# A change to a kernel

A Trainium2 kernel in raw Bass. Each change is traced through the code before it is run; then its result is given, and at the end why.

## The inputs

From the reference program:

~~~python
kernel_name = 'mk_xattn_ffn_d2_seqx_r8_96eee0'
~~~

The reference program's inputs, by name, type and shape:

~~~text
x: float32 [8, 256, 128]
ctx_1024: float32 [8, 256, 128]
itok_BxS_8_8191: int32 [8, 256]
itok_BxS2_1_8191: int32 [8, 256]
mask_BxSxS2_if1: int32 [8, 256, 256]
L0_xattn_wq_w: float32 [128, 128]
L0_xattn_wq_b: float32 [128]
L0_xattn_wk_w: float32 [128, 128]
L0_xattn_wk_b: float32 [128]
L0_xattn_wv_w: float32 [128, 128]
L0_xattn_wv_b: float32 [128]
L0_xattn_wo_w: float32 [128, 128]
L0_xattn_wo_b: float32 [128]
L0_ffn_Wg: float32 [128, 8]
L0_ffn_bg: float32 [8]
L0_ffn_W1: float32 [8, 128, 512]
L0_ffn_b1: float32 [8, 512]
L0_ffn_W2: float32 [8, 512, 128]
L0_ffn_b2: float32 [8, 128]
L1_xattn_W_q: float32 [128, 128]
L1_xattn_W_k: float32 [128, 128]
L1_xattn_W_v: float32 [128, 128]
L1_xattn_W_o: float32 [128, 128]
L1_ffn_W_fc: float32 [512, 128]
L1_ffn_W_proj: float32 [128, 512]
~~~

## The kernel

This version passes the check below. Parts that the changes do not touch are left out, as marked.

~~~python
from contextlib import ExitStack
import numpy as np
import concourse.bass as bass
from concourse import mybir
F32 = mybir.dt.float32
F16 = mybir.dt.float16
BF16 = mybir.dt.bfloat16
I32 = mybir.dt.int32
U32 = mybir.dt.uint32
ALU = mybir.AluOpType
ACT = mybir.ActivationFunctionType
AX = mybir.AxisListType
P = 128
B, S, D, H = 8, 256, 128, 16
DH = D // H
QT = S // P
NT = B * QT
HG = 4
NG = H // HG
# ... lines 20 to 28 left out
MROW = 64.0
WS = 64.0
XT_BUFS, X_BUFS, H_BUFS, HF_BUFS, Y_BUFS = 4, 3, 4, 3, 3
PARTS = 3
KB = 32
KS = KB // 4
NBUF = 3
MASKED = -1e30
def constants():
    eye = np.eye(P, dtype=np.float32)
    before = np.triu(np.ones((P, P), np.float32), 1)
    rows = np.zeros((P, 2), np.float32)
    for r in range(P):
        rows[r, 0] = MROW if r % 4 == 3 and r % KB // 4 < PARTS else 0.0
        rows[r, 1] = MROW if r < KB and PARTS <= r % KS < 2 * PARTS else 0.0
# ... lines 44 to 51 left out
    return {"c_eye": eye, "c_before": before, "c_rows": rows, "c_slope": slope_col,
            "c_route": route}
def layer(index, sem):
    names = ["ctx_loaded", "norm_own", "xvar", "xrstd", "xn_ready", "xnT_done", "xnT_copied",
             "q_done", "q_copied", "k_done", "k_copied", "v_done", "v_copied", "q_hi", "q_lo",
             "k_hi", "k_lo", "k_rep", "q_tile", "p1_done", "max_done", "m_parts", "own",
             "mT_done", "mT_copied", "m_rows", "p2_done", "exp_done", "pv_done", "o_copied", "ot_done",
             "ot_norm", "o_rc", "aT_done", "aT_copied", "op_done", "x_added"]
    ly = {n: sem(f"L{index}_{n}") for n in names}
    ly.update(index=index, bias=index == 0, position=index == 1)
    if ly["position"]:
        ly["k_pos"] = sem(f"L{index}_k_pos")
        ly["ot_sum"] = sem(f"L{index}_ot_sum")
    else:
        ly["x_biased"] = sem(f"L{index}_x_biased")
    return ly
def build(nc, t, out):
    with ExitStack() as ctx:
        def sb(name, shape, dt=F32):
            return ctx.enter_context(nc.sbuf_tensor(name, shape, dt))
        def psum(name, shape, dt=F32):
            return ctx.enter_context(nc.psum_tensor(name, shape, dt))
        def sem(name):
            return ctx.enter_context(nc.semaphore(name))
        X = sb("X", [P, NT + QT, D])
        eye = sb("eye", [P, P])
        eye16 = sb("eye16", [P, P], F16)
        rows = sb("rows", [P, 2])
        W = {}
        for L in range(2):
            for n in "qkvo":
                W[n, L] = sb(f"w{n}{L}", [P, D])
        qkb = sb("qkb", [P, 2])
        qkbs = sb("qkbs", [P, 2])
        vb = sb("vb", [P, D])
        ob = sb("ob", [P, D])
        ctxT = [sb(f"ctxT{i}", [P, S]) for i in range(2)]
        xn = [sb(f"xn{i}", [P, QT, D]) for i in range(2)]
        st6 = sb("st6", [P, QT, 6])
        mv = sb("mv", [P, QT, 2])
        ve = sb("ve", [P, QT])
# ... lines 93 to 98 stand in the diff
        q_lo = [sb(f"q_lo{i}", [P, S], F16) for i in range(2)]
        k_hi, k_lo = sb("k_hi", [P, S], F16), sb("k_lo", [P, S], F16)
        Qt = [sb(f"Qt{i}", [P, NG, S], F16) for i in range(NBUF)]
        Kt = [sb(f"Kt{i}", [P, NG, S], F16) for i in range(NBUF)]
        q_const = sb("q_const", [KB, NG, S], F16)
        Vt = [sb(f"Vt{i}", [P, QT, H, 32]) for i in range(2)]
        nm = [sb(f"nm{i}", [P, 2, QT, HG, 2]) for i in range(2)]
        mr = sb("mr", [P, QT, 8])
        mparts = [sb(f"mparts{i}", [P, 2, QT, HG, KS, 2], F16) for i in range(2)]
        mT = [sb(f"mT{i}", [2 * KB, S], F16) for i in range(2)]
        Pt = [sb(f"Pt{i}", [P, HG, QT * S]) for i in range(NG)]
        Osb = [sb(f"Osb{i}", [P, NG, S]) for i in range(2)]
        rc = sb("rc", [P, QT, H])
        rsum = sb("rsum", [P, QT, H])
        attn = sb("attn", [P, QT, D])
        aT = sb("aT", [P, S])
        S1 = [psum(f"S1_{i}", [P, QT, S]) for i in range(2)]
        S2 = [psum(f"S2_{i}", [P, 2, QT, S]) for i in range(2)]
        M = [psum(f"M{i}", [P, 512]) for i in range(2)]
        M16 = [m[:, :].bitcast(F16) for m in M]
        O_BANK = (1, 0, 1, 1)
        pos_i = sb("pos_i", [P, S], I32)
        pos_f = sb("pos_f", [P, S])
        slope = sb("slope", [P, 1])
        pos_r = sb("pos_r", [P, S])
        pos_parts = sb("pos_parts", [P, KS, S], F16)
        mask_bias = sb("mask_bias", [P, NT, S], BF16)
        eye_bf = sb("eye_bf", [P, P], BF16)
        mask_min = sb("mask_min", [P, 1])
        mask_hit = sb("mask_hit", [P, 1])
        mask_any = sb("mask_any", [P, 1], I32)
        mk = {n: sem(f"mask_{n}") for n in ("raw", "own", "count", "any")}
        ly = [layer(0, sem), layer(1, sem)]
        loaded, loaded_x, loaded_late, pos_stored = sem("loaded"), sem("loaded_x"), sem("loaded_late"), sem("pos_stored")
# ... lines 133 to 140 stand in the diff
        b1c = sb("b1c", [P, HC, NE])
        braw = sb("braw", [P, NE * D // P])
        brest = sb("brest", [P, NE * D // P])
        bparts = sb("bparts", [P, PARTS, NE * D // P], F16)
        b2rows = sb("b2rows", [P, NE * D], F16)
        ones16 = sb("ones16", [P, P], F16)
        wg = sb("wg", [P, NE])
        bg = sb("bg", [P, NE])
        xn2 = Pt[2][:, :, :].rearrange("p i (t d) -> p (i t) d", d=D)
        before = sb("before", [P, P])
        ones32 = sb("ones32", [P, P])
        route_c = sb("route_c", [P, 3, P])
        logit = sb("logit", [P, NT, NE])
        top = sb("top", [P, NT])
        onehot = sb("onehot", [P, NT, NE])
        t1 = sb("t1", [P, NT, NE])
        t2 = sb("t2", [P, NT, NE])
        first = sb("first", [P, NT])
        gate = sb("gate", [P, NT])
        gsum = sb("gsum", [P, NT])
        tot = sb("tot", [P, NE, NT])
        cum = sb("cum", [P, NE, NT])
        rbase = sb("rbase", [P, NE, NT])
        cnt_i = sb("cnt_i", [P, NE], I32)
        cnt_s = sb("cnt_s", [P, NE], I32)
# ... lines 166 to 173 left out
        zero = sb("zero", [P, D])
# ... lines 175 to 187 left out
        moe = {n: sem(f"moe_{n}") for n in (
# ... lines 189 to 191 left out
        moe["xt"] = [sem(f"moe_xt{i}") for i in range(XT_BUFS)]
        moe["stored"] = [sem(f"moe_stored{i}") for i in range(Y_BUFS)]
# ... lines 194 to 203 left out
        ff = {n: sem(f"ff_{n}") for n in ("norm_own", "var", "rstd", "xn", "xT", "xTc", "h", "relu", "sq", "y",
                                          "yc", "mem", "above", "spike", "count", "out", "stored0", "stored1")}
        block = ctx.enter_context(nc.Block())
# ... lines 207 to 211 left out
        def exists(s, d):
            return s is None or 0 <= s + d < B
        def attention_on_tensor(pe, ly, masked, ffn=None):
            def rows_of(h):
                return slice(KB * (h % HG), KB * (h % HG) + KB)
            def p1(b, h, q):
                mm = pe.matmul(S1[h % 2][:, q, :], Qt[b % NBUF][rows_of(h), h // HG, q * P:(q + 1) * P],
                               Kt[b % NBUF][rows_of(h), h // HG, :], start=True, stop=not masked)
                if masked:
                    mm = pe.matmul(S1[h % 2][:, q, :], eye_bf[:, :], mask_bias[:, b * QT + q, :], start=False, stop=True)
                return mm
            def p2(b, pair, hh, k):
                h = 2 * (pair ^ 1) + hh
                mm = pe.matmul(S2[pair % 2][:, hh, k, :], Kt[b % NBUF][rows_of(h), h // HG, k * P:(k + 1) * P],
                               Qt[b % NBUF][rows_of(h), h // HG, :], start=True, stop=not masked)
                for q in range(QT if masked else 0):
                    mm = pe.matmul(S2[pair % 2][:, hh, k, q * P:(q + 1) * P],
                                   mask_bias[:, b * QT + q, k * P:(k + 1) * P], eye_bf[:, :],
                                   start=False, stop=q == QT - 1)
                return mm
            def scores(b, i, nxt, cur):
                for hh in range(2):
                    h = 2 * i + hh
                    if nxt:
                        if h == 0:
                            pe.wait_ge(ly["q_tile"], 64 * (b + 2))
                            pe.wait_ge(ly["k_rep"], 48 * (b + 2))
# ... lines 239 to 256 left out
            def pv(b, par, g):
# ... lines 258 to 260 left out
                for k in range(QT):
                    for i in range(HG):
                        mm = pe.matmul(M[O_BANK[g]][32 * i:32 * i + 32, 0:S], Vt[par][:, k, HG * g + i, :],
                                       Pt[g][:, i, k * S:(k + 1) * S], start=(k == 0), stop=(k == QT - 1))
                mm.then_inc(ly["pv_done"], 1)
            def m_turn(b, par, half, bank):
                pe.wait_ge(ly["m_parts"], 2 * b + half + 1)
                for q in range(QT):
                    mm = pe.transpose(M16[bank][0:2 * KB, q * P:(q + 1) * P],
                                      mparts[par][:, half, q, :, :, :].rearrange("p i k g -> p (i k g)"), eye16[:, :])
                mm.then_inc(ly["mT_done"], 1)
            def slot_fn(b, par, s):
                new, nxt, cur, old, older = (exists(s, d) for d in (2, 1, 0, -1, -2))
                par1 = 1 - par
                if s == -1 and ly["bias"]:
# ... lines 276 to 286 left out
                if new:
# ... lines 288 to 298 left out
                    for q in range(QT):
                        mm = pe.transpose(M[0][:, q * P:(q + 1) * P], xn[par][:, q, :], eye[:, :])
# ... lines 301 to 333 left out
                def o_turn(q):
                    for g in range(NG):
                        mm = pe.transpose(M[1][:, g * P:(g + 1) * P], Osb[par1][:, g, q * P:(q + 1) * P], eye[:, :])
# ... lines 337 to 340 left out
                gate = s == B and ly["bias"]
# ... lines 342 to 362 left out
                if old:
                    pe.wait_ge(ly["ot_norm"], 2 * b)
                    for q in range(QT):
                        mm = pe.transpose(M[1][:, q * P:(q + 1) * P], attn[:, q, :], eye[:, :])
# ... lines 367 to 373 left out
                        pe.wait_ge(ly["o_copied"], 4 * b + 2)
                    else:
                        pe.wait_ge(ly["x_added"], b - 1)
                    for q in range(QT):
                        mm = pe.matmul(M[0][:, q * D:(q + 1) * D], aT[:, q * P:(q + 1) * P], W["o", ly["index"]][:, :],
                                       start=True, stop=True)
                    mm.then_inc(ly["op_done"], 1)
                if cur:
                    if old:
                        pe.wait_ge(ly["aT_copied"], b)
                    else:
                        pe.wait_ge(ly["o_copied"], 4 * b + 1)
                    pv(b, par, 2)
            slots_loop(pe, slot_fn)
        def first_keys_on_tensor(pe, ly):
            pe.wait_ge(ly["ctx_loaded"], 16)
            pe.matmul(M[0][:, 0:S], W["k", ly["index"]][:, :], ctxT[0][:, :], start=True, stop=True).then_inc(ly["k_done"], 1)
        def keys_on_scalar(act, ly, b, nxt):
            act.wait_ge(ly["k_done"], b + 3)
            if nxt:
                act.wait_ge(ly["k_lo"], b + 2)
            act.activation(kf[:, :], M[0][:, 0:S], ACT.Identity, bias=qkbs[:, 1:2] if ly["bias"] else 0.0,
                           scale=QK).then_inc(ly["k_copied"], 1)
            act.wait_ge(ly["k_copied"], b + 3)
# ... lines 398 to 403 stand in the diff
                act.activation(Osb[par][:, g, :], M[O_BANK[g]][:, 0:S], ACT.Copy).then_inc(ly["o_copied"], 1)
            def slot_fn(b, par, s):
                new, nxt, cur, old, older = (exists(s, d) for d in (2, 1, 0, -1, -2))
                def exp(i):
                    if not cur:
                        return
                    if i % 2 == 0 and old:
                        act.wait_ge(ly["pv_done"], 4 * b - 3 + i // 2)
                    act.wait_ge(ly["p2_done"], 8 * b + i + 1)
                    j = 1 - i % 2
                    act.activation(Pt[i // 2][:, 2 * j:2 * j + 2, :].rearrange("p a n -> p (a n)"),
                                   S2[i % 2][:, :, :, :].rearrange("p a k n -> p (a k n)"), ACT.Exp,
                                   scale=1.0 / SC).then_inc(ly["exp_done"], 1)
                def m_copy(bb, half, bank):
                    act.wait_ge(ly["mT_done"], 2 * bb + half + 1)
                    if bb > 0:
                        act.wait_ge(ly["m_rows"], 16 * (2 * bb + half - 1))
                    act.activation(mT[half][:, :], M16[bank][0:2 * KB, 0:S], ACT.Copy).then_inc(ly["mT_copied"], 1)
                exp(0)
                if cur:
                    m_copy(b, 1, 1)
                if new:
                    act.wait_ge(ly["xnT_done"], b + 3)
                    if nxt:
                        act.wait_ge(ly["q_done"], b + 2)
                    act.activation(xnT[:, :], M[0][:, 0:S], ACT.Copy).then_inc(ly["xnT_copied"], 1)
                exp(1)
                if old:
                    o_copy(b - 1, 1 - par, 3)
                if ffn and s == B:
                    ffn_start(ffn, -2)
                if new:
                    act.wait_ge(ly["q_done"], b + 3)
                    if nxt:
                        act.wait_ge(ly["q_lo"], b + 2)
                    act.activation(qf[:, :], M[0][:, 0:S], ACT.Identity, bias=qkbs[:, 0:1] if ly["bias"] else 0.0,
                                   scale=QK / float(np.sqrt(DH))).then_inc(ly["q_copied"], 1)
                    act.wait_ge(ly["q_copied"], b + 3)
# ... lines 442 to 447 stand in the diff
                exp(3)
                if cur:
                    if older:
                        act.wait_ge(ly["ot_done"], 2 * b - 2)
                    o_copy(b, par, 0)
                exp(4)
                if ffn and s == B - 1:
                    ffn_start(ffn, -3)
                if nxt:
                    m_copy(b + 1, 0, 0)
                exp(5)
                if cur:
                    o_copy(b, par, 1)
                exp(6)
                gate = s == B and ly["bias"]
                if gate:
                    gate_copies(act, 0, 4)
                if old:
                    act.wait_ge(ly["aT_done"], b)
                    if older:
                        act.wait_ge(ly["op_done"], b - 1)
                    act.activation(aT[:, :], M[1][:, 0:S], ACT.Copy).then_inc(ly["aT_copied"], 1)
                if gate:
                    gate_copies(act, 4, GATE_AHEAD)
                exp(7)
                if cur:
                    o_copy(b, par, 2)
            slots_loop(act, slot_fn)
        def carrier_on_vector(v):
            v.tensor_copy(carried_v[:, :], mhalf[:, 0:QT])
        def norm_stats(v, b, own, var):
            for q in range(QT):
                i = v.bn_stats(st6[:, q, :], X[:, b * QT + q, :])
            i.then_inc(own, 1)
            v.wait_ge(own, 2 * b + 1)
            carrier_on_vector(v)
            for q in range(QT):
                i = v.bn_aggr(mv[:, q, :], st6[:, q, :])
            i.then_inc(own, 1)
            v.wait_ge(own, 2 * b + 2)
            v.tensor_scalar(ve[:, :], mv[:, :, 1], EPS, None, ALU.add).then_inc(var, 1)
        def norm_apply(v, b, dst, rst, done):
            v.wait_ge(rst, b + 1)
            for q in range(QT):
                i = v.tensor_scalar(dst[:, q, :], X[:, b * QT + q, :], mv[:, q, 0:1], rstd[:, q:q + 1],
                                    ALU.subtract, ALU.mult)
            i.then_inc(done, 1)
# ... lines 495 to 500 stand in the diff
                v.tensor_reduce(nm[par][:, h // 8, :, h % HG, h // HG % 2], S1[h % 2][:, :, :], AX.X, ALU.max, negate=True)\
                 .then_inc(ly["max_done"], 1)
            def parts(b, par, half):
                own = nm[par][:, half, :, :, :].rearrange("p q i g -> p (q i) g")
                part = [mparts[par][:, half, :, :, c, :].rearrange("p q i g -> p (q i) g") for c in range(PARTS)]
                rest = mr[:, :, :].rearrange("p q (i g) -> p (q i) g", i=HG)
                base = 6 * b + 3 * half
                v.wait_ge(ly["max_done"], 16 * b + 8 * half + 8)
                if not (isinstance(b, int) and b < 2):
                    v.wait_ge(ly["mT_done"], 2 * b - 3 + half)
                v.tensor_scalar(part[0], own, 1.0 / MROW, None, ALU.mult).then_inc(ly["own"], 1)
                v.wait_ge(ly["own"], base + 1)
                v.scalar_tensor_tensor(rest, own, 1.0 / MROW, part[0], ALU.mult, ALU.subtract).then_inc(ly["own"], 1)
                v.wait_ge(ly["own"], base + 2)
                v.tensor_copy(part[1], rest).then_inc(ly["own"], 1)
                v.wait_ge(ly["own"], base + 3)
                v.tensor_tensor(part[2], rest, part[1], ALU.subtract).then_inc(ly["m_parts"], 1)
            def o_norm(b, q):
                ot = M[1][:, :].rearrange("p (h r) -> p h r", r=32)
                v.wait_ge(ly["ot_done"], 2 * b + q + 1)
                if ly["position"]:
                    v.tensor_scalar(rsum[:, q, :], ot[:, :, DH], 1.0, None, ALU.add).then_inc(ly["ot_sum"], 1)
                    v.wait_ge(ly["ot_sum"], 2 * b + q + 1)
                    v.reciprocal(rc[:, q, :], rsum[:, q, :]).then_inc(ly["o_rc"], 1)
                else:
                    v.reciprocal(rc[:, q, :], ot[:, :, DH]).then_inc(ly["o_rc"], 1)
                v.wait_ge(ly["o_rc"], 2 * b + q + 1)
                if q == 0 and not (isinstance(b, int) and b == 0):
                    v.wait_ge(ly["aT_done"], b)
                v.tensor_tensor(attn[:, q, :].rearrange("p (h d) -> p h d", d=DH), ot[:, :, 0:DH],
                                rc[:, q, :].unsqueeze(2).to_broadcast([P, H, DH]), ALU.mult).then_inc(ly["ot_norm"], 1)
            def slot_fn(b, par, s):
                nxt, cur, old = (exists(s, d) for d in (1, 0, -1))
                ahead = s is None or s <= 5
                def r(i):
                    if nxt:
                        reduce(b + 1, 1 - par, 2 * i)
                        reduce(b + 1, 1 - par, 2 * i + 1)
                if cur:
                    parts(b, par, 1)
                r(0)
                if s == -1 and ly["bias"]:
                    v.wait_ge(loaded_x, 16 * N_LOADS_X)
                gathering = ly["position"] and s == -1
                if s == -2 and ly["position"]:
                    v.wait_ge(moe["gathered1"], 16 * QT)
# ... lines 547 to 558 stand in the diff
                    v.wait_ge(ly["v_done"], b + 2)
                    if old:
                        v.wait_ge(ly["pv_done"], 4 * b)
                    src = M[0][:, 0:S].rearrange("p (k h d) -> p k h d", k=QT, h=H)
                    dst = Vt[1 - par]
                    if ly["bias"]:
                        for k in range(QT):
                            i = v.tensor_tensor(dst[:, k, :, 0:DH], src[:, k], vb[:, :].rearrange("p (h d) -> p h d", d=DH),
                                                ALU.add)
                    else:
                        i = v.tensor_copy(dst[:, :, :, 0:DH], src)
                    i.then_inc(ly["v_copied"], 1)
                r(4)
                if gathering:
                    v.wait_ge(moe["gathered"], 16 * (NT - 2 * QT))
                    add_experts(v, 2 * QT, NT)
                    norm_stats(v, b + 3, ly["norm_own"], ly["xvar"])
                if ffn and s == B - 1:
                    ffn_start(ffn, -3)
                if s == B - 1 and ly["bias"]:
                    gate_stats(v, 0, GATE_AHEAD * QT)
                    gate_variances(v, 0, GATE_AHEAD * QT)
                if s == B and ly["bias"]:
                    v.wait_ge(ly["pv_done"], NG * B - 1)
                    gate_norms(v, 0, GATE_AHEAD)
# ... lines 584 to 591 left out
                if old and ly["bias"]:
                    for q in range(QT):
                        i = v.tensor_tensor(X[:, (b - 1) * QT + q, :], X[:, (b - 1) * QT + q, :], ob[:, :], ALU.add)
# ... lines 595 to 599 left out
                if old:
                    v.wait_ge(ly["op_done"], b)
                    if ly["bias"]:
                        v.wait_ge(ly["x_biased"], b)
                    for q in range(QT):
                        x = X[:, (b - 1) * QT + q, :]
                        i = v.tensor_tensor(x, M[0][:, q * D:(q + 1) * D], x, ALU.add)
                    i.then_inc(ly["x_added"], 1)
            slots_loop(v, slot_fn)
        def key_rests_on_gpsimd(pool, ly, b, nxt):
            if nxt:
                pool.wait_ge(ly["k_rep"], 48 * (b + 2))
            pool.wait_ge(ly["k_hi"], b + 3)
            pool.tensor_tensor(k_lo[:, :], kf[:, :], k_hi[:, :], ALU.subtract).then_inc(ly["k_lo"], 1)
        def attention_on_gpsimd(pool, ly):
            def slot_fn(b, par, s):
                new, nxt, cur = (exists(s, d) for d in (2, 1, 0))
                gathering = ly["position"] and s == -1
                if (s is None or s <= 5) and not gathering:
# ... lines 619 to 622 left out
                    key_rests_on_gpsimd(pool, ly, -2, False)
                if not new:
                    return
                if cur:
                    pool.wait_ge(ly["q_tile"], 64 * (b + 1))
                pool.wait_ge(ly["q_hi"], b + 3)
                pool.tensor_tensor(q_lo[par][:, :], qf[:, :], q_hi[par][:, :], ALU.subtract).then_inc(ly["q_lo"], 1)
                if keys_ahead(ly, s) and ly["position"]:
                    gather(pool, 2 * QT + 3, NT)
                    return
                if not keys_ahead(ly, s):
                    key_rests_on_gpsimd(pool, ly, b, nxt)
                if gathering:
                    norm_root(pool, b + 3, ly["xvar"], ly["xrstd"])
            slots_loop(pool, slot_fn)
        def load_weights(sp, n):
            sp.dma_start(w_ff[:, W_CHUNK * n:W_CHUNK * n + W_CHUNK, :], t["w"][:, W_CHUNK * n:W_CHUNK * n + W_CHUNK, :]) \
              .then_inc(moe["weights"], 16)
        def context_on_sync(sp, ly, b, par):
            sp.dma_start(ctxT[par][:, :], t["ctxT"][:, b + 2, :]).then_inc(ly["ctx_loaded"], 16)
        def keys_on_sync(sp, ly, b, nxt):
            sp.wait_ge(ly["k_lo"], b + 3)
            if nxt:
                sp.wait_ge(ly["k_rep"], 48 * (b + 2))
            if b >= 1:
# ... lines 648 to 654 stand in the diff
                else:
                    sp.wait_ge(pos_stored, 16)
                sp.dma_start(tile[3:P:4, :, :], pos_dram[b + 2, :, :, :].rearrange("(g i) k n -> (i k) g n", i=HG)) \
                  .then_inc(ly["k_pos"], 16)
        def attention_on_sync(sp, ly, late):
            def rows_of_maximum(b, half):
                sp.wait_ge(ly["mT_copied"], 2 * b + half + 1)
                if 2 * b + half:
                    sp.wait_ge(ly["m_rows"], 16 * (2 * b + half))
                sp.dma_start(Qt[b % NBUF][3:P:4, 2 * half:2 * half + 2, :], mT[half][:, :]).then_inc(ly["m_rows"], 16)
            def slot_fn(b, par, s):
                new, nxt, cur = (exists(s, d) for d in (2, 1, 0))
# ... lines 667 to 695 stand in the diff
            v.wait_ge(ly[0]["x_added"], end // QT)
            for i in range(start, end):
                ii = v.bn_stats(st_all[:, i, :], X[:, i, :])
            ii.then_inc(moe["norm_own"], 1)
        def gate_variances(v, start, end):
            n = 2 if start else 0
            v.wait_ge(moe["norm_own"], n + 1)
            for i in range(start, end):
                ii = v.bn_aggr(mv_all[:, i, :], st_all[:, i, :])
            ii.then_inc(moe["norm_own"], 1)
            v.wait_ge(moe["norm_own"], n + 2)
            v.tensor_scalar(ve_all[:, start:end], mv_all[:, start:end, 1], EPS, None, ALU.add).then_inc(moe["var"], 1)
        def gate_norms(v, start, end):
            v.wait_ge(moe["rstd"], 2 if start else 1)
            for b in range(start, end):
                for i in range(b * QT, b * QT + QT):
                    ii = v.tensor_scalar(xn2[:, i, :], X[:, i, :], mv_all[:, i, 0:1], rstd_all[:, i:i + 1],
                                         ALU.subtract, ALU.mult)
                ii.then_inc(moe["xn"], 1)
        def gate_on_vector(v):
            gate_stats(v, GATE_AHEAD * QT, NT)
            gate_variances(v, GATE_AHEAD * QT, NT)
            gate_norms(v, GATE_AHEAD, B)
            v.wait_ge(loaded_late, 16 * N_LATE)
            v.wait_ge(moe["gm"], B)
            v.tensor_tensor(logit[:, :, :], S1[0][:, 0, 0:NT * NE].rearrange("p (t e) -> p t e", e=NE),
                            bg[:, :].unsqueeze(1).to_broadcast([P, NT, NE]), ALU.add).then_inc(moe["logit"], 1)
        def gate_on_gpsimd(pool):
            for n, ts in enumerate((slice(0, GATE_AHEAD * QT), slice(GATE_AHEAD * QT, NT))):
                pool.wait_ge(moe["var"], n + 1)
                pool.tensor_tensor(rstd_all[:, ts], ve_all[:, ts], mhalf[:, ts], ALU.pow).then_inc(moe["rstd"], 1)
        def gate_bank(b):
            return S2[b % 2][:, 0, :, 0:P]
        def gate_products(pe, start, end):
            if start == 0:
                pe.wait_ge(loaded_late, 16 * N_LATE)
                pe.wait_ge(ly[0]["max_done"], H * B)
            for b in range(start, end):
                if b < B:
# ... lines 735 to 737 left out
                    for q in range(QT):
                        mm = pe.transpose(gate_bank(b)[:, q, :], xn2[:, b * QT + q, :], eye[:, :])
# ... lines 740 to 761 left out
        def gate_on_scalar(act):
            gate_copies(act, GATE_AHEAD, B)
            act.wait_ge(moe["r"], 5)
            act.activation(t2[:, :, :].rearrange("p t e -> p (t e)"), t1[:, :, :].rearrange("p t e -> p (t e)"),
                           ACT.Exp).then_inc(moe["exp"], 1)
        def route_on_vector(v):
# ... lines 768 to 775 left out
            step(v.tensor_reduce(top[:, :], logit[:, :, :], AX.X, ALU.max))
            step(v.tensor_tensor(t1[:, :, :], logit[:, :, :], top[:, :].unsqueeze(2).to_broadcast(te), ALU.is_equal))
            step(v.tensor_tensor(t2[:, :, :], t1[:, :, :], num, ALU.mult))
            step(v.tensor_reduce(first[:, :], t2[:, :, :], AX.X, ALU.min))
# ... lines 780 to 783 left out
            step(v.tensor_tensor_scan(cum[:, :, :].rearrange("p e t -> p (e t)"), route_c[:, 1, :],
                                      tot[:, :, :].rearrange("p e t -> p (e t)"), 0.0, ALU.mult, ALU.add))
            step(v.tensor_scalar(cnt_i[:, :], cum[:, :, NT - 1], float(P - 1), None, ALU.add))
            step(v.tensor_scalar(cnt_s[:, :], cnt_i[:, :], 7, None, ALU.arith_shift_right))
            step(v.tensor_copy(ntile[:, :], cnt_s[:, :]))
            step(v.tensor_tensor_scan(tend[:, :], ones32[:, 0:NE], ntile[:, :], 0.0, ALU.mult, ALU.add))
            step(v.tensor_tensor(tstart[:, :], tend[:, :], ntile[:, :], ALU.subtract))
            step(v.tensor_tensor(rbase[:, :, :], cum[:, :, :], tot[:, :, :], ALU.subtract))
            step(v.scalar_tensor_tensor(rbase[:, :, :], tstart[:, :].unsqueeze(2).to_broadcast([P, NE, NT]), float(P),
                                        rbase[:, :, :], ALU.mult, ALU.add))
            step(v.tensor_tensor(cum[:, :, :], M[0][:, 0:P].rearrange("p (t e) -> p e t", e=NE), rbase[:, :, :], ALU.add))
            step(v.tensor_tensor(cum[:, :, :], cum[:, :, :], onehot[:, :, :].rearrange("p t e -> p e t"), ALU.mult))
            step(v.tensor_reduce(slotf[:, :], cum[:, :, :].rearrange("p e t -> p t e"), AX.X, ALU.add))
# ... lines 797 to 800 left out
            step(v.tensor_reduce(expf[:, :], cmp[:, :, :], AX.X, ALU.add))
            v.tensor_scalar(expert[:, :], expf[:, :], float(NE - 1), None, ALU.min).then_inc(moe["slots"], 1)
            v.wait_ge(moe["exp"], 1)
            step(v.tensor_reduce(gsum[:, :], t2[:, :, :], AX.X, ALU.add))
            v.reciprocal(gate[:, :], gsum[:, :]).then_inc(moe["gate"], 1)
        def biases_on_vector(v):
# ... lines 807 to 818 left out
            v.tensor_scalar(pos_r[:, :], pos_f[:, :], slope[:, 0:1], SC / MROW, ALU.mult, ALU.mult).then_inc(parts_made, 1)
            v.wait_ge(parts_made, 4)
            v.tensor_copy(pos_parts[:, PARTS, :], pos_r[:, :]).then_inc(parts_made, 1)
            v.wait_ge(parts_made, 5)
            v.tensor_tensor(pos_r[:, :], pos_r[:, :], pos_parts[:, PARTS, :], ALU.subtract).then_inc(parts_made, 1)
            v.wait_ge(parts_made, 6)
            v.tensor_copy(pos_parts[:, PARTS + 1, :], pos_r[:, :]).then_inc(parts_made, 1)
            v.wait_ge(parts_made, 7)
            v.tensor_tensor(pos_parts[:, PARTS + 2, :], pos_r[:, :], pos_parts[:, PARTS + 1, :], ALU.subtract).then_inc(parts_made, 1)
# ... lines 828 to 833 left out
        def mask_on_vector(v):
# ... lines 835 to 839 left out
            v.tensor_reduce(mask_min[:, :], mask_bias[:, :, :].rearrange("p t n -> p (t n)"), AX.X, ALU.min).then_inc(mk["own"], 1)
# ... lines 841 to 893 left out
        def experts_on_tensor(pe):
            pe.wait_ge(moe["slots"], 2)
            pe.wait_ge(moe["weights"], 16 * B)
            pe.wait_ge(moe["brows"], 16 * PARTS)
# ... lines 898 to 901 left out
            def experts_of(j, n):
                _, values = nc.values_load_multi_w_load_instructions(
                    expert[0:1, j:j + n], engines=[mybir.EngineType.PE], min_val=0, max_val=NE - 1,
                    skip_runtime_bounds_check_because="a tile's expert is a count of experts, clamped to the last")
# ... lines 906 to 915 left out
            def turn(j):
# ... lines 917 to 921 left out
                pe.transpose(M[j % 2][:, 0:P], xt[j % XT_BUFS][:, :], eye[:, :]).then_inc(moe["tT"], 1)
# ... lines 923 to 931 left out
            def slot_fn(s):
                if s >= 1 and (s - 1) % 4 == 0 and is_tile(s - 1):
                    for n, e in enumerate(experts_of(s - 1, min(4, SLOT_TILES - s + 1))):
# ... lines 935 to 942 left out
        def experts_on_scalar(act):
            keys_on_scalar(act, ly[1], -2, False)
            act.wait_ge(moe["slots"], 2)
            for j in range(SLOT_TILES):
# ... lines 947 to 950 left out
                for c in range(HC):
                    i = act.activation(hf[j % HF_BUFS][:, c * P:(c + 1) * P],
                                       S2[j % H_BUFS // 2][:, j % 2, c // 2, (c % 2) * P:(c % 2 + 1) * P],
                                       ACT.Silu, bias=b1c[:, c, bass.ds(e, 1)])
# ... lines 955 to 981 left out
        def add_experts(v, start, end):
            for i in range(start, end):
                ii = v.scalar_tensor_tensor(X[:, i, :], yg[:, i, :], gate[:, i:i + 1], X[:, i, :], ALU.mult, ALU.add)
# ... lines 985 to 996 left out
        def ffn_on_vector(v):
# ... lines 998 to 1001 left out
            def membrane(b, par, new):
# ... lines 1003 to 1006 left out
                for k in range(1, STEPS):
# ... lines 1008 to 1011 left out
                    v.scalar_tensor_tensor(tmp[:, :], mem[par][:, k - 1, :], BETA, mem[par][:, 0, :], ALU.mult, ALU.add) \
# ... lines 1013 to 1018 left out
            def result(b, par):
# ... lines 1020 to 1022 left out
                v.scalar_tensor_tensor(fin[par][:, :, :].rearrange("p q d -> p (q d)"), S1[1][:, 0, :], 1.0 / STEPS,
                                       X[:, bass.ds(QT * b, QT), :].rearrange("p q d -> p (q d)"),
                                       ALU.mult, ALU.add).then_inc(ff["out"], 1)
# ... lines 1026 to 1038 left out
        def ffn_on_tensor(pe):
            def slot_fn(b, par, s):
# ... lines 1041 to 1050 left out
                if exists(s, 3):
# ... lines 1052 to 1054 left out
                    for q in range(QT):
                        mm = pe.transpose(S1[0][:, q, 0:P], xn[1 - par][:, q, :], eye[:, :])
# ... lines 1057 to 1066 left out
                if exists(s, -1):
# ... lines 1068 to 1070 left out
                    for k in range(STEPS):
                        mm = pe.matmul(S1[1][:, 0, :], eye16[:, :], spike[1 - par][:, k, :], start=(k == 0),
# ... lines 1073 to 1075 left out
        def ffn_on_scalar(act):
            def slot_fn(b, par, s):
                if exists(s, -1):
# ... lines 1079 to 1081 left out
                    act.activation(above[:, :, :], mem[1 - par][:, 0:STEPS, :], ACT.Relu, bias=minus_one[:, :]) \
# ... lines 1083 to 1103 left out
                if exists(s, -1):
                    act.wait_ge(ff["above"], b)
                    if reused(b - 1):
                        act.wait_ge(ff["count"], b - 2)
                    act.activation(spike[1 - par][:, :, :], above[:, :, :], ACT.Sign).then_inc(ff["spike"], 1)
            return slot_fn
        def ffn_on_sync(sp):
            for b in range(B):
                sp.wait_ge(ff["out"], b + 1)
                sp.dma_start(out[b, :, :].rearrange("(q p) d -> p q d", p=P), fin[b % 2][:, :, :]) \
                  .then_inc(ff[f"stored{b % 2}"], 16)
            for par in range(2):
                sp.wait_ge(ff[f"stored{par}"], 16 * (B // 2))
        @block.sync
        def _(sp):
            first = QT * 2
            context_on_sync(sp, ly[0], -2, 0)
            for dst, src in [(W["k", 0][:, :], t["wk0"]), (X[:, 0:first, :], t["x"][:, 0:first, :]), (W["q", 0][:, :], t["wq0"])]:
                sp.dma_start(dst, src).then_inc(loaded, 16)
            for dst, src in [(X[:, first:NT, :], t["x"][:, first:NT, :]), (W["v", 0][:, :], t["wv0"]),
                             (W["o", 0][:, :], t["wo0"])]:
                sp.dma_start(dst, src).then_inc(loaded_x, 16)
            late = [(W[n, 1][:, :], t[f"w{n}1"]) for n in "qkvo"]
            late += [(slope[:, :], t["c_slope"]), (before[:, :], t["c_before"]), (route_c[:, :, :], t["c_route"]),
                     (wg[:, :], t["wg"]), (bg[:, :], t["bg"].partition_broadcast(P)), (braw[:, :], t["braw"]), (b1c[:, :, :], t["b1c"]),
# ... lines 1129 to 1137 stand in the diff
            sp.wait_ge(moe["bsplit"], 4)
            for c in range(PARTS):
                sp.dma_start(b2rows[c:c + 1, :], bparts[:, c, :]).then_inc(moe["brows"], 16)
            sp.wait_ge(parts_made, N_PARTS_MADE)
            sp.dma_start(pos_dram.rearrange("b h k n -> (b h) k n"), pos_parts[:, :, :]).then_inc(pos_stored, 16)
            experts_on_sync(sp)
            attention_on_sync(sp, ly[1], [])
# ... lines 1145 to 1152 stand in the diff
            gather_on_gpsimd(pool)
            attention_on_gpsimd(pool, ly[1])
            ffn_on_gpsimd(pool)
        @block.scalar
        def _(act):
            for dst, src in [(qkb[:, :], t["qkb"]), (eye[:, :], t["c_eye"]), (rows[:, :], t["c_rows"])]:
# ... lines 1159 to 1166 stand in the diff
            experts_on_scalar(act)
            ffn = ffn_on_scalar(act)
            attention_on_scalar(act, ly[1], ffn)
# ... lines 1170 to 1202 stand in the diff
            biases_on_vector(v)
            mask_on_vector(v)
            experts_on_vector(v)
            ffn = ffn_on_vector(v)
            attention_on_vector(v, ly[1], ffn)
            ffn_loop(v, ffn)
# ... lines 1209 to 1215 stand in the diff
            mask_on_tensor(pe)
            experts_on_tensor(pe)
            pe.wait_ge(mk["any"], 1)
            any_masked = pe.value_load(mask_any[0:1, 0:1], min_val=0, max_val=1)
            ffn = ffn_on_tensor(pe)
            with pe.If(any_masked == 1):
                attention_on_tensor(pe, ly[1], True, ffn)
            with pe.Else():
                attention_on_tensor(pe, ly[1], False, ffn)
            ffn_loop(pe, ffn)
def head_order():
    return [(HG * g + i) * DH + d for i in range(HG) for d in range(DH) for g in range(NG)]
def kernel(**inputs):
    import concourse.bacc as bacc
    from concourse.bass_utils import run_bass_kernel_spmd
    a = {k: np.asarray(v) for k, v in inputs.items()}
    lay = np.ascontiguousarray
    qo = ko = head_order()
    arrays = {
        "x": lay(a["x"].reshape(NT, P, D).transpose(1, 0, 2)),
        "ctxT": lay(a["ctx_1024"].transpose(2, 0, 1)),
        "pos": lay(a["itok_BxS2_1_8191"]),
        "qkb": lay(np.stack([a["L0_xattn_wq_b"][qo], a["L0_xattn_wk_b"][ko]], axis=1)),
        "vb": a["L0_xattn_wv_b"], "ob": a["L0_xattn_wo_b"],
# ... lines 1240 to 1248 left out
    for L, names in enumerate((("L0_xattn_wq_w", "L0_xattn_wk_w", "L0_xattn_wv_w", "L0_xattn_wo_w"),
# ... lines 1250 to 1261 left out
~~~

## The check

Each version is built for the chip and then run in the instruction-level simulator with its race detector on. The run must end, and the outputs must be finite and agree with the reference within bounds. A version can fail by a data race, a semaphore race, a deadlock, NaN or inf, wrong values, a read of memory that it has not written, or a refusal by the build. The simulator fills memory that was never written with NaN and refuses most reads of bytes that still belong to an earlier tile.

## Change 1, to the kernel above

~~~diff
--- before.py
+++ after.py
@@ -93,6 +93,7 @@
         rstd = sb("rstd", [P, QT])
         carried_v = sb("carried_v", [P, QT])
         mhalf = sb("mhalf", [P, NT])
+        table_warm = sb("table_warm", [P, 1])
         xnT = sb("xnT", [P, S])
         qf, kf = sb("qf", [P, S]), sb("kf", [P, S])
         q_hi = [sb(f"q_hi{i}", [P, S], F16) for i in range(2)]
@@ -133,8 +134,7 @@
         inited, zeroed = sem("inited"), sem("zeroed")
         N_LOADS, N_LOADS_X, N_LATE = 6, 5, 21
         N_PARTS_MADE = 8
-        N_ZEROED = NBUF + 1 + 2 + 2 + 1
-        N_INIT = 6 + NBUF + 1 + 2 + 2 + 1 + 4
+        INIT_KEYS, INIT_TILES, INIT_SECOND, N_INIT = 16, 18, 23, 26
         pos_dram = nc.dram_tensor("pos_parts_dram", (B, H, KS, S), F16).ap()
         parts_made = sem("parts_made")
         w_ff = sb("w_ff", [P, W_BLOCKS, P])
@@ -398,6 +398,12 @@
             if nxt:
                 act.wait_ge(ly["k_rep"], 48 * (b + 2))
             act.activation(k_hi[:, :], kf[:, :], ACT.Copy).then_inc(ly["k_hi"], 1)
+            if b == -2:
+                act.wait_ge(ly["k_hi"], 1)
+                if ly["bias"]:
+                    act.wait_ge(inited, INIT_TILES)
+                for block in (0, 2):
+                    act.dma_start(Kt[0][block:P:4, :, :], k_hi[:, :]).then_inc(ly["k_rep"], 16)
         def attention_on_scalar(act, ly, ffn=None):
             def o_copy(b, par, g):
                 act.wait_ge(ly["pv_done"], 4 * b + g + 1)
@@ -442,6 +448,10 @@
                     if cur:
                         act.wait_ge(ly["q_tile"], 64 * (b + 1))
                     act.activation(q_hi[par][:, :], qf[:, :], ACT.Copy).then_inc(ly["q_hi"], 1)
+                    if s == -2:
+                        act.wait_ge(ly["q_hi"], 1)
+                        for block in range(2):
+                            act.dma_start(Qt[0][block:P:4, :, :], q_hi[par][:, :]).then_inc(ly["q_tile"], 16)
                 exp(2)
                 if new and not keys_ahead(ly, s):
                     keys_on_scalar(act, ly, b, nxt)
@@ -495,6 +505,19 @@
         def norm_root(pool, b, var, rst):
             pool.wait_ge(var, b + 1)
             pool.tensor_tensor(rstd[:, :], ve[:, :], mhalf[:, 0:QT], ALU.pow).then_inc(rst, 1)
+        def first_tiles_on_vector(v):
+            v.tensor_scalar(Kt[0][:, :, :], Kt[0][:, :, :], rows[:, 0:1], None, ALU.add).then_inc(inited, 1)
+            v.tensor_scalar(q_const[:, :, :], q_const[:, :, :], rows[0:KB, 1:2], None, ALU.add).then_inc(inited, 1)
+        def other_tiles_on_vector(v):
+            v.tensor_copy(eye16[:, :], eye[:, :]).then_inc(inited, 1)
+            v.tensor_copy(eye_bf[:, :], eye[:, :]).then_inc(inited, 1)
+            for i in range(1, NBUF):
+                v.memset(Kt[i][:, :, :], 0.0).then_inc(inited, 1)
+            v.memset(Vt[1][:, :, :, :], 0.0).then_inc(inited, 1)
+            v.wait_ge(inited, INIT_SECOND)
+            v.memset(Vt[1][:, :, :, DH], 1.0).then_inc(inited, 1)
+            for i in range(1, NBUF):
+                v.tensor_scalar(Kt[i][:, :, :], Kt[i][:, :, :], rows[:, 0:1], None, ALU.add).then_inc(inited, 1)
         def attention_on_vector(v, ly, ffn=None):
             def reduce(b, par, h):
                 v.wait_ge(ly["p1_done"], 16 * b + h + 1)
@@ -547,12 +570,16 @@
                     add_experts(v, QT, 2 * QT)
                 if ahead and not gathering:
                     norm_stats(v, b + 3, ly["norm_own"], ly["xvar"])
+                if s == -3 and ly["bias"]:
+                    first_tiles_on_vector(v)
                 r(1)
                 r(2)
                 if ahead and not gathering:
                     if nxt:
                         v.wait_ge(ly["xnT_done"], b + 2)
                     norm_apply(v, b + 3, xn[1 - par], ly["xrstd"], ly["xn_ready"])
+                if s == -2 and ly["bias"]:
+                    other_tiles_on_vector(v)
                 r(3)
                 if nxt:
                     parts(b + 1, 1 - par, 0)
@@ -648,7 +675,8 @@
                 sp.wait_ge(ly["p2_done"], 8 * b)
             tile = Kt[(b + 2) % NBUF]
             for block, src in enumerate((k_hi, k_lo, k_hi)):
-                sp.dma_start(tile[block:P:4, :, :], src[:, :]).then_inc(ly["k_rep"], 16)
+                if b > -2 or src is k_lo:
+                    sp.dma_start(tile[block:P:4, :, :], src[:, :]).then_inc(ly["k_rep"], 16)
             if ly["position"]:
                 if nxt:
                     sp.wait_ge(ly["k_pos"], 16 * (b + 2))
@@ -667,29 +695,34 @@
                 if new and cur:
                     sp.wait_ge(ly["v_done"], b + 1)
                     sp.wait_ge(ly["k_done"], b + 1)
+                if s == -1 and ly["bias"]:
+                    sp.wait_ge(inited, N_INIT)
                 if new and not keys_ahead(ly, s):
                     context_on_sync(sp, ly, b, par)
                 if cur:
                     rows_of_maximum(b, 1)
                 if new:
-                    sp.wait_ge(ly["q_lo"], b + 3)
                     if nxt:
                         sp.wait_ge(ly["q_tile"], 64 * (b + 2))
                     if b >= 1:
                         sp.wait_ge(ly["p2_done"], 8 * b)
                     tile = Qt[(b + 2) % NBUF]
-                    for block, src in enumerate((q_hi, q_hi, q_lo)):
-                        sp.dma_start(tile[block:P:4, :, :], src[par][:, :]).then_inc(ly["q_tile"], 16)
                     sp.dma_start(tile[3:P:4, :, :], q_const[:, :, :]).then_inc(ly["q_tile"], 16)
+                    if s > -2:
+                        sp.wait_ge(ly["q_hi"], b + 3)
+                        for block in range(2):
+                            sp.dma_start(tile[block:P:4, :, :], q_hi[par][:, :]).then_inc(ly["q_tile"], 16)
+                    sp.wait_ge(ly["q_lo"], b + 3)
+                    sp.dma_start(tile[2:P:4, :, :], q_lo[par][:, :]).then_inc(ly["q_tile"], 16)
                     if not keys_ahead(ly, s):
                         keys_on_sync(sp, ly, b, nxt)
-                if s in (-1, 0, 1):
-                    for dst, src in late[s + 1::3]:
-                        sp.dma_start(dst, src).then_inc(loaded_late, 16)
                 if ly["bias"] and cur:
                     load_weights(sp, b)
                 if nxt:
                     rows_of_maximum(b + 1, 0)
+                if s in (-1, 0, 1):
+                    for dst, src in late[s + 1::3]:
+                        sp.dma_start(dst, src).then_inc(loaded_late, 16)
             slots_loop(sp, slot_fn)
         GATE_AHEAD = B - 2
         def gate_stats(v, start, end):
@@ -1129,9 +1162,9 @@
                      (wfc[:, :], t["wfc"]), (wpr[:, :, :], t["wpr"])]
             late += [(pos_i[b * H:(b + 1) * H, :], t["pos"][b:b + 1, :].partition_broadcast(H)) for b in range(B)]
             assert len(late) == N_LATE
+            sp.wait_ge(inited, INIT_TILES)
             keys_on_sync(sp, ly[0], -2, False)
             attention_on_sync(sp, ly[0], late)
-            sp.wait_ge(inited, N_INIT)
             sp.dma_start(xs_dram.rearrange("(j p) d -> p j d", p=P), zero[:, :].unsqueeze(1).to_broadcast([P, SLOT_TILES, D])) \
               .then_inc(moe["zfill"], 16)
             mask_on_sync(sp)
@@ -1145,8 +1178,9 @@
             ffn_on_sync(sp)
         @block.gpsimd
         def _(pool):
-            pool.wait_ge(loaded, 16 * N_LOADS)
-            pool.wait_ge(inited, N_INIT)
+            pool.memset(pos_parts[:, :, :], 0.0).then_inc(zeroed, 1)
+            pool.wait_ge(zeroed, 1)
+            pool.memset(pos_parts[:, 0:PARTS, :], MROW).then_inc(zeroed, 1)
             attention_on_gpsimd(pool, ly[0])
             gate_on_gpsimd(pool)
             scatter_on_gpsimd(pool)
@@ -1159,8 +1193,9 @@
                 act.dma_start(dst, src).then_inc(loaded, 16)
             for dst, src in [(vb[:, :], t["vb"].partition_broadcast(P)), (ob[:, :], t["ob"].partition_broadcast(P))]:
                 act.dma_start(dst, src).then_inc(loaded_x, 16)
-            act.wait_ge(loaded, 16 * N_LOADS)
-            act.wait_ge(inited, N_INIT)
+            act.wait_ge(inited, 1)
+            act.activation(table_warm[:, :], mhalf[:, 0:1], ACT.Exp).then_inc(zeroed, 1)
+            act.wait_ge(inited, INIT_KEYS)
             keys_on_scalar(act, ly[0], -2, False)
             attention_on_scalar(act, ly[0])
             gate_on_scalar(act)
@@ -1170,33 +1205,24 @@
             ffn_loop(act, ffn)
         @block.vector
         def _(v):
-            v.memset(X[:, NT:NT + QT, :], 0.0).then_inc(inited, 1)
             v.memset(mhalf[:, :], -0.5).then_inc(inited, 1)
             v.memset(minus_one[:, :], -1.0).then_inc(inited, 1)
-            v.memset(zero[:, :], 0.0).then_inc(inited, 1)
             v.memset(ones32[:, :], 1.0).then_inc(inited, 1)
             v.memset(ones16[:, :], 1.0 / WS).then_inc(inited, 1)
-            for i in range(NBUF):
-                v.memset(Kt[i][:, :, :], 0.0).then_inc(zeroed, 1)
-            v.memset(q_const[:, :, :], 0.0).then_inc(zeroed, 1)
+            v.memset(X[:, NT:NT + QT, :], 0.0).then_inc(inited, 1)
+            v.memset(zero[:, :], 0.0).then_inc(inited, 1)
+            v.memset(Kt[0][:, :, :], 0.0).then_inc(inited, 1)
+            v.memset(q_const[:, :, :], 0.0).then_inc(inited, 1)
             for i in range(2):
-                v.memset(mparts[i][:, :, :, :, :, :], 0.0).then_inc(zeroed, 1)
-                v.memset(Vt[i][:, :, :, :], 0.0).then_inc(zeroed, 1)
-            v.memset(pos_parts[:, :, :], 0.0).then_inc(zeroed, 1)
-            v.wait_ge(zeroed, N_ZEROED)
+                v.memset(mparts[i][:, :, :, :, :, :], 0.0).then_inc(inited, 1)
+            v.memset(Vt[0][:, :, :, :], 0.0).then_inc(inited, 1)
+            v.wait_ge(inited, 11)
             for i in range(2):
                 v.memset(mparts[i][:, :, :, :, PARTS:2 * PARTS, :].rearrange("p a q i k g -> p (a q i) (k g)"), MROW).then_inc(inited, 1)
-                v.memset(Vt[i][:, :, :, DH], 1.0).then_inc(inited, 1)
-            v.memset(pos_parts[:, 0:PARTS, :], MROW).then_inc(inited, 1)
+            v.memset(Vt[0][:, :, :, DH], 1.0).then_inc(inited, 1)
             v.wait_ge(loaded, 16 * N_LOADS)
-            for i in range(NBUF):
-                v.tensor_scalar(Kt[i][:, :, :], Kt[i][:, :, :], rows[:, 0:1], None, ALU.add).then_inc(inited, 1)
-            v.tensor_scalar(q_const[:, :, :], q_const[:, :, :], rows[0:KB, 1:2], None, ALU.add).then_inc(inited, 1)
-            v.tensor_copy(eye16[:, :], eye[:, :]).then_inc(inited, 1)
-            v.tensor_copy(eye_bf[:, :], eye[:, :]).then_inc(inited, 1)
             v.tensor_scalar(qkbs[:, 0:1], qkb[:, 0:1], QK / float(np.sqrt(DH)), None, ALU.mult).then_inc(inited, 1)
             v.tensor_scalar(qkbs[:, 1:2], qkb[:, 1:2], QK, None, ALU.mult).then_inc(inited, 1)
-            v.wait_ge(inited, N_INIT)
             attention_on_vector(v, ly[0])
             gate_on_vector(v)
             route_on_vector(v)
@@ -1209,7 +1235,6 @@
         @block.tensor
         def _(pe):
             pe.wait_ge(loaded, 16 * N_LOADS)
-            pe.wait_ge(inited, N_INIT)
             first_keys_on_tensor(pe, ly[0])
             attention_on_tensor(pe, ly[0], False)
             gate_on_tensor(pe)
~~~

### Trace

1. Inventory, in diff order.
 - New SBUF tensor `table_warm` [P,1] F32.
 - `N_ZEROED` is removed; `INIT_KEYS, INIT_TILES, INIT_SECOND, N_INIT = 16, 18, 23, 26`.
 - `keys_on_scalar`: at `b == -2` two ACT DMAs write blocks 0 and 2 of `Kt[0]` (`k_rep`).
 - ACT slot: at `s == -2` two DMAs write blocks 0 and 1 of `Qt[0]` (`q_tile`).
 - New vector helpers `first_tiles_on_vector` and `other_tiles_on_vector`, called at s = -3 and s = -2 of layer 0.
 - `keys_on_sync` sends only `k_lo` at b = -2; the sync slot is reordered and gains a wait on `N_INIT` at s = -1; the `late` loads move down.
 - SP waits `INIT_TILES` before its first keys.
 - Pool loses its two waits and gains two memsets of `pos_parts` on `zeroed`.
 - ACT loses its waits and gains the `table_warm` Exp, on `zeroed`, and a wait on `INIT_KEYS`.
 - The vector prologue is rearranged; PE loses its `inited` wait.

2. Counts on `inited`. The vector prologue gives mhalf 1, minus_one 2, ones32 3, ones16 4, X pad 5, zero 6, `Kt[0]` 7, `q_const` 8, mparts 9 and 10, `Vt[0]` 11. `v.wait_ge(inited, 11)` follows. Then mparts MROW 12 and 13, `Vt[0]` ones 14, qkbs 15 and 16, which equals `INIT_KEYS`. The first-tile helper gives 17 and 18, `INIT_TILES`. The other helper gives eye16 19, eye_bf 20, `Kt[1]` 21, `Kt[2]` 22, `Vt[1]` 23, then waits 23, then 24, 25 and 26. All four constants match, and one engine makes every printed increment.

3. Does the in-place add on `Kt[0]` read a memset that has not landed? It reads increments 7 and 8, and the wait for 11 stands before it. `rows` is covered by `v.wait_ge(loaded, 16 * N_LOADS)`. `Kt[1]` and `Kt[2]` (21, 22) sit behind the wait for 23. Closed.

4. Keys, b = -2. ACT sends `k_hi` to blocks 0 and 2 after `act.wait_ge(ly["k_hi"], 1)` and, in layer 0, after `INIT_TILES`. SP sends `k_lo` to block 1 after its own `INIT_TILES`. That is 32 + 16 = 48, so a wait for `48 * (b + 2)` at b = -1 still means all three. In layer 1, does ACT overwrite `Kt[0]` while layer 0 reads it? ACT's last layer 0 exp, b = 7, waited `p2_done` 64, and TensorE matmuls complete in order by the Trainium skill's tensor engine page. The last batch in slot 0 is b = 6, so that closes.

5. Queries, s = -2. ACT contributes 2 x 16 after `q_hi` reaches 1; SP contributes `q_const` and `q_lo`, 2 x 16. The total is 64, and the first wait is for 64 at b = -1. For s = -1, SP sends const, two q_hi blocks and q_lo, again 64. `q_const` reads lie after SP's wait for 18. `b % NBUF` indexes Python lists, so b is an integer there and `b == -2` and `b > -2` are plain comparisons. The name `block` in these functions is local and does not touch `nc.Block`. Closed.

6. Can the waits form a cycle at the start? SP issues its input loads before waiting for 18. Vector reaches 18 in s = -3 after `norm_stats`, which needs only loads and its own increments. ACT waits for 16, and PE starts `k_done` from the loads. Increment 26 comes in vector s = -2 after `norm_apply`, whose root comes from pool and whose transposes need no SP slot s = -1. No cycle in the printed lines.

7. Removed consumer waits. Pool's `mhalf` read in `norm_root` follows `var`, which vector raises after it waited for 11. PE's `eye16` read follows `m_parts`, raised after the wait for 23. PE's `Kt` reads follow `k_rep`, and for slots 1 and 2 SP waited for 26 first. `zero` is read by an SP DMA after that same wait. ACT's `qkbs` is covered by 16, which also follows vector's wait on `loaded`. Each of these closes.

8. `pos_parts` on pool:
 `pool.memset(pos_parts[:, :, :], 0.0).then_inc(zeroed, 1)`
 `pool.wait_ge(zeroed, 1)`
 `pool.memset(pos_parts[:, 0:PARTS, :], MROW).then_inc(zeroed, 1)`
 The wait is meant to order the zero fill before the MROW fill of planes 0 to 2. Who else increments `zeroed`? ACT does: `act.activation(table_warm[:, :], mhalf[:, 0:1], ACT.Exp).then_inc(zeroed, 1)`, after `act.wait_ge(inited, 1)`. The vector prologue no longer uses that semaphore.

9. Is ACT's increment ordered with pool's wait? ACT waits only for the `mhalf` memset on vector; nothing from pool reaches ACT before it, and pool waits for nothing before its first memset. So the value 1 can come either from pool's own memset of 8 x 256 elements per partition or from ACT's one-element Exp. In the second case the wait passes while the zero fill may still be running. The shared count is 3 and the wait asks for 1, unlike `k_rep` and `q_tile`, whose waits ask for whole totals.

10. Could another line make the two increments ordered? ACT's later waits come after its increment, and pool's later ones after its wait, so neither helps. The GPSIMD page of the Trainium skill says consecutive pool instructions are not a barrier between cores; with the same partition served by the same core the bytes may still come out right, so wrong values are not the likely symptom. The ambiguity of the semaphore remains on every schedule.

11. Remaining places. The `late` loads moved below `rows_of_maximum(b + 1, 0)` are still issued in slots -1, 0 and 1, with the same count. `table_warm` is written and never read; `mhalf` is awaited by `inited` 1. Any wait for Pool's fill of `pos_parts` inside `biases_on_vector` itself would be in its left-out lines; vector's `xrstd` waits come before it.

12. Weighing. Counts, tile ordering and start-up waits hold. The one fault is `pool.wait_ge(zeroed, 1)`, which two unordered increments from different engines can meet. It stands at the start of the program and does not depend on timing to exist; a data race on `pos_parts` would be only its consequence. The forecast is a report of a semaphore race.

Verdict before the run: it fails with a semaphore race (chance of passing: 8 in 100).

### Result

The version failed with a semaphore race.

~~~text
SemaphoreRace: Activation (I-816) increments semaphore 186:zeroed from 2 to 3 and is not ordered after Pool (I-559)'s wait for it >= 1, which can be met by Pool (I-557) (incremented it to 1) and also by this update: on hardware the wait may pass after either.
~~~

## Trying a fix

Steps 8 and 9 found this fault. Pool's I-559 is the one with the wait for `zeroed` >= 1, and I-557 the first `pos_parts` memset. Activation's I-816 is the `table_warm` Exp, here taking the count from 2 to 3. That Exp needs no increment.

~~~diff
--- before.py
+++ after.py
@@ -1195,5 +1195,5 @@
                 act.dma_start(dst, src).then_inc(loaded_x, 16)
             act.wait_ge(inited, 1)
-            act.activation(table_warm[:, :], mhalf[:, 0:1], ACT.Exp).then_inc(zeroed, 1)
+            act.activation(table_warm[:, :], mhalf[:, 0:1], ACT.Exp)
             act.wait_ge(inited, INIT_KEYS)
             keys_on_scalar(act, ly[0], -2, False)
~~~

Only Pool's two memsets now raise `zeroed`, and the second comes after the wait for the first, so nothing else can meet it. No printed line reads `table_warm` or waits for the Exp's count; a left-out wait for 3 is unlikely. An ACT instruction without an increment is already used. The remaining risk is a hidden race, most likely between Pool's `pos_parts` fills and the later vector writes, which the `xrstd` waits should order. A pass is likely. Chance of passing: 84 in 100.

The patched version passed the check.

The run confirms that without ACT's increment no race on `zeroed` is left and that no other fault shows in the simulator; the patched version was not run on a chip. The patch cures the fault: Pool's wait for 1 can be met by its own zero fill alone. The Exp stays, but it raises no semaphore of its own now. That no left-out line waits for 3 was a guess, and the pass agrees with it.

## Why change 1 failed

The settled rule for a wait for at least a count decides the case: an increment that the wait did not count, and that could help to meet it in place of a counted one, is safe only when it is ordered after the wait, or after the increments that the wait counted. ACT's was ordered after neither. Before the change, Vector alone raised `zeroed` in the printed lines, and `v.wait_ge(zeroed, N_ZEROED)` asked for all nine increments.

Harm on a chip is unclear: both memsets start at the same partition, and the GPSIMD page of the Trainium skill says a core starts instruction N+1 once it finishes its share of N, which may keep the bytes right.

The trace in hindsight. The forecast before the first run was right, and steps 8 and 9 decided it. Their shared total of 3 agrees with the message. The recounts hold: 16, 18, 23 and 26 on `inited`, 48 on `k_rep`, 64 on `q_tile`. The patched version's pass, with ACT's increment on `zeroed` removed and nothing else changed, supports the closings of steps 2 to 7 in the simulator. Step 11 left open whether `biases_on_vector` waits for Pool's fill of `pos_parts`; those lines are left out, and the patched version passed with them as they are.

To carry over. When a change adds an increment to an existing semaphore, above all from another engine or a DMA, list every increment that could meet each wait on it, and check that the new one is ordered after any wait that it could help to meet but that does not count it, or after the increments which that wait counts. If the new increment is on a compute instruction and nothing waits for it, it can be left out.
